# Lighter engine barriers and block exits, and a single up-front staging of the last token destinations for the expert output additions

A Trainium2 kernel in raw Bass, reviewed for correctness before it was run.

## The reference

~~~python
import numpy as np
import jax
import jax.numpy as jnp
def _softmax(x, axis=-1):
    return jax.nn.softmax(x, axis=axis)
def _gelu(x):
    return jax.nn.gelu(x, approximate=True)
def _silu(x):
    return jax.nn.silu(x)
def _sigmoid(x):
    return jax.nn.sigmoid(x)
def _layernorm(x, axis=-1, eps=1e-05):
    m = jnp.mean(x, axis=axis, keepdims=True)
    v = jnp.var(x, axis=axis, keepdims=True)
    return (x - m) / jnp.sqrt(v + eps)
def _scatter_add(tgt, idx, src, axis=0):
    return tgt.at[idx].add(src)
def _segment_sum(src, seg, n):
    return jax.ops.segment_sum(src, seg, n)
kernel_name = 'mk_gnn_ffn_d1_gnn_r8_21ac81'
def setup_inputs(seed: int=0):
    np.random.seed(seed)
    _w = jnp.asarray
    def _rec_inputs():
        import jax
        import jax.numpy as jnp
        _gk = jax.random.key(seed)
        x = -0.0003713 + 1 * jax.random.normal(jax.random.fold_in(_gk, 1), (6250, 256), jnp.float32)
        _s = jax.random.randint(jax.random.fold_in(_gk, 2), (100000,), 0, 6250, jnp.int32)
        _d = jax.random.randint(jax.random.fold_in(_gk, 3), (100000,), 0, 6250, jnp.int32)
        _loop = jnp.arange(6250, dtype=jnp.int32)
        src = jnp.concatenate([_s, _d, _loop])
        dst = jnp.concatenate([_d, _s, _loop])
        _o = jnp.argsort(dst, stable=True)
        src = src[_o]
        dst = dst[_o]
        return (x, src, dst)
    x, src, dst = _rec_inputs()
    def _L0_gnn_setup():
        import jax, jax.numpy as jnp
        import numpy as np
        N_NODES = 6250
        def _gcn_conv(x, W, b, src, dst, n):
            h = x @ W
            loop = jnp.arange(n, dtype=src.dtype)
            src_sl = jnp.concatenate([src, loop])
            dst_sl = jnp.concatenate([dst, loop])
            deg = jax.ops.segment_sum(jnp.ones_like(dst_sl, dtype=h.dtype), dst_sl, num_segments=n)
            dinv = jnp.where(deg > 0, jax.lax.rsqrt(deg), 0.0)
            norm = dinv[src_sl] * dinv[dst_sl]
            msgs = h[src_sl] * norm[:, None]
            out = jax.ops.segment_sum(msgs, dst_sl, num_segments=n)
            return out + b
        key = jax.random.key(seed)
        k0, k1, k2, k3 = jax.random.split(key, 4)
        d = 256
        E = 50000
        scale = 1.0 / np.sqrt(d)
        x = jax.random.normal(k0, (N_NODES, d), dtype=jnp.float32)
        edge_index = jax.random.randint(k1, (2, E), 0, N_NODES, dtype=jnp.int64)
        W1 = jax.random.normal(k2, (d, d), dtype=jnp.float32) * scale
        b1 = jnp.zeros((d,), dtype=jnp.float32)
        W2 = jax.random.normal(k3, (d, d), dtype=jnp.float32) * scale
        b2 = jnp.zeros((d,), dtype=jnp.float32)
        return {'x': x, 'edge_index': edge_index, 'W1': W1, 'b1': b1, 'W2': W2, 'b2': b2}
    _L0_gnn_all = _L0_gnn_setup()
    _L0_gnn_in = {k: v for k, v in _L0_gnn_all.items() if k in ('W1', 'b1', 'W2', 'b2')}
    del _L0_gnn_all
    def _L0_ffn_setup():
        import jax, jax.numpy as jnp
        import numpy as np
        TOP_K = 2
        LN_EPS = 1e-05
        key = jax.random.key(seed)
        ks = jax.random.split(key, 8)
        B, S, D, E, H = (16, 1024, 256, 8, 1024)
        x = jax.random.normal(ks[0], (B, S, D), dtype=jnp.float32)
        Wr = jax.random.normal(ks[1], (D, E), dtype=jnp.float32) * 0.1
        br = jnp.zeros((E,), dtype=jnp.float32)
        ln_g = jnp.ones((E, D), dtype=jnp.float32)
        ln_b = jnp.zeros((E, D), dtype=jnp.float32)
        W1 = jax.random.normal(ks[2], (E, D, H), dtype=jnp.float32) * (1.0 / np.sqrt(D))
        b1 = jnp.zeros((E, H), dtype=jnp.float32)
        W2 = jax.random.normal(ks[3], (E, H, D), dtype=jnp.float32) * (1.0 / np.sqrt(H))
        b2 = jnp.zeros((E, D), dtype=jnp.float32)
        return {'x': x, 'Wr': Wr, 'br': br, 'ln_g': ln_g, 'ln_b': ln_b, 'W1': W1, 'b1': b1, 'W2': W2, 'b2': b2}
    _L0_ffn_all = _L0_ffn_setup()
    _L0_ffn_in = {k: v for k, v in _L0_ffn_all.items() if k in ('Wr', 'br', 'ln_g', 'ln_b', 'W1', 'b1', 'W2', 'b2')}
    del _L0_ffn_all
    return {'x': x, 'src': src, 'dst': dst, 'L0_gnn_W1': _L0_gnn_in['W1'], 'L0_gnn_b1': _L0_gnn_in['b1'], 'L0_gnn_W2': _L0_gnn_in['W2'], 'L0_gnn_b2': _L0_gnn_in['b2'], 'L0_ffn_Wr': _L0_ffn_in['Wr'], 'L0_ffn_br': _L0_ffn_in['br'], 'L0_ffn_ln_g': _L0_ffn_in['ln_g'], 'L0_ffn_ln_b': _L0_ffn_in['ln_b'], 'L0_ffn_W1': _L0_ffn_in['W1'], 'L0_ffn_b1': _L0_ffn_in['b1'], 'L0_ffn_W2': _L0_ffn_in['W2'], 'L0_ffn_b2': _L0_ffn_in['b2']}
def reference(x, src, dst, L0_gnn_W1, L0_gnn_b1, L0_gnn_W2, L0_gnn_b2, L0_ffn_Wr, L0_ffn_br, L0_ffn_ln_g, L0_ffn_ln_b, L0_ffn_W1, L0_ffn_b1, L0_ffn_W2, L0_ffn_b2):
    import jax
    import jax.numpy as jnp
    def _L0_gnn_ref(x, edge_index, W1, b1, W2, b2):
        import jax, jax.numpy as jnp
        import numpy as np
        N_NODES = 6250
        def _gcn_conv(x, W, b, src, dst, n):
            h = x @ W
            loop = jnp.arange(n, dtype=src.dtype)
            src_sl = jnp.concatenate([src, loop])
            dst_sl = jnp.concatenate([dst, loop])
            deg = jax.ops.segment_sum(jnp.ones_like(dst_sl, dtype=h.dtype), dst_sl, num_segments=n)
            dinv = jnp.where(deg > 0, jax.lax.rsqrt(deg), 0.0)
            norm = dinv[src_sl] * dinv[dst_sl]
            msgs = h[src_sl] * norm[:, None]
            out = jax.ops.segment_sum(msgs, dst_sl, num_segments=n)
            return out + b
        src, dst = (edge_index[0], edge_index[1])
        h = _gcn_conv(x, W1, b1, src, dst, N_NODES)
        h = jax.nn.relu(h)
        h = _gcn_conv(h, W2, b2, src, dst, N_NODES)
        h = jax.nn.relu(h)
        return h
    def _L0_ffn_ref(x, Wr, br, ln_g, ln_b, W1, b1, W2, b2):
        import jax, jax.numpy as jnp
        import numpy as np
        TOP_K = 2
        LN_EPS = 1e-05
        B, S, D = x.shape
        N = B * S
        xt = x.reshape(N, D)
        logits = xt @ Wr + br
        probs = jax.nn.softmax(logits, axis=-1)
        top_p, top_idx = jax.lax.top_k(probs, TOP_K)
        weights = top_p / top_p.sum(axis=-1, keepdims=True)
        mu = xt.mean(axis=-1, keepdims=True)
        var = ((xt - mu) ** 2).mean(axis=-1, keepdims=True)
        xn = (xt - mu) * jax.lax.rsqrt(var + LN_EPS)
        xe = xn[None, :, :] * ln_g[:, None, :] + ln_b[:, None, :]
        h = jax.nn.gelu(jnp.einsum('end,edh->enh', xe, W1) + b1[:, None, :], approximate=False)
        y = jnp.einsum('enh,ehd->end', h, W2) + b2[:, None, :]
        y_tok = jnp.transpose(y, (1, 0, 2))
        sel = jnp.take_along_axis(y_tok, top_idx[:, :, None], axis=1)
        out = (weights[:, :, None] * sel).sum(axis=1)
        return out.reshape(B, S, D)
    edge_index = jnp.stack([src, dst])
    x = x + _L0_gnn_ref(_layernorm(x, axis=-1), edge_index, L0_gnn_W1, L0_gnn_b1, L0_gnn_W2, L0_gnn_b2)
    x = x + _L0_ffn_ref(_layernorm(x, axis=-1)[None], L0_ffn_Wr, L0_ffn_br, L0_ffn_ln_g, L0_ffn_ln_b, L0_ffn_W1, L0_ffn_b1, L0_ffn_W2, L0_ffn_b2)[0]
    return x
_drawn_inputs = setup_inputs
def setup_inputs(seed=0):
    import zlib
    import numpy as np
    out = dict(_drawn_inputs(seed))
    spreads = {'L0_gnn_b1': (0.0, 0.1),
     'L0_gnn_b2': (0.0, 0.1),
     'L0_ffn_br': (0.0, 0.1),
     'L0_ffn_ln_g': (1.0, 0.2),
     'L0_ffn_ln_b': (0.0, 0.1),
     'L0_ffn_b1': (0.0, 0.1),
     'L0_ffn_b2': (0.0, 0.1)}
    factors = {}
    for name, (base, spread) in spreads.items():
        noise = np.random.default_rng([zlib.crc32(name.encode()), seed]).standard_normal(out[name].shape)
        drawn = base * np.exp(spread * noise) if base else spread * noise
        out[name] = jnp.asarray(drawn.astype(out[name].dtype))
    for name, factor in factors.items():
        out[name] = (out[name] * factor).astype(out[name].dtype)
    return out
~~~

## The kernel before

This version passed the check below.

Parts that the change does not touch are left out, as marked.

~~~python
import math
from contextlib import ExitStack
import concourse.bass as bass
from concourse import mybir
P = 128
D = 256
KF = D // P
NODES = 6250
BLOCKS = -(-NODES // P)
PAD_NODES = BLOCKS * P
ROWS = PAD_NODES + P
EDGES = 206250
EDGE_TILES = -(-EDGES // P)
WIN = 8
WINS = PAD_NODES // WIN
EDGE_PAD = EDGE_TILES * P + 36 * P
BLOCK_WINS = P // WIN
CELLS = WIN * BLOCKS
ITEMS = EDGES // P + WINS
ITEM_COLS = -(-ITEMS // P)
EXPERTS = 8
HIDDEN = 1024
HB = HIDDEN // P
PAIR = 2 * P
ALL_TILES = (2 * PAD_NODES + EXPERTS * (P - 1)) // P
PAIRS = 48
SINGLES = ALL_TILES - 2 * PAIRS
UNITS = PAIRS + SINGLES
TOKEN_TILES = ALL_TILES + ALL_TILES % 2
EARLY = 28
EARLY_PAIRS = EARLY - EXPERTS
EARLY_TILES = 2 * EARLY_PAIRS
LATE_PAIRS = PAIRS - EARLY_PAIRS
LATE_UNITS = LATE_PAIRS + SINGLES
LATE_TILES = TOKEN_TILES - EARLY_TILES
NOWHERE = 16384
EPS = 1e-5
SCALE = 64.0
# ... lines 39 to 43 left out
ALU = mybir.AluOpType
ACT = mybir.ActivationFunctionType
AX = mybir.AxisListType
GRP = 13
GROUPS = EDGE_TILES // GRP
DIFFS = 6
HRING = 4
HTURNS = GROUPS // HRING
BANK = 512
RING = 4
U = 7
TURNS = BLOCKS // U
R = BLOCKS
LANES = 7
G = 3
ADJ_TURNS = BLOCKS
ADJ_ITEMS = ADJ_TURNS * R
BANKS = 4
COUNT_SCALE = 0.25
STEP = 2
BANK_ITEMS = 5
SPAN = BANK_ITEMS * STEP
BANKS_ALL = NODES // SPAN
COLS = -(-BANKS_ALL // P)
COL_ITEMS = BANK_ITEMS * P
ALL_ITEMS = COLS * COL_ITEMS
CELLS2 = STEP * BLOCKS
CHUNK = 4 * P
FOLDS = ((0, 2), (2, 4), (4, 5))
LANE_BANKS = 3
RING_BANKS = 4 * LANE_BANKS
SLOTS_R = RING_BANKS * BANK_ITEMS
SEEK_V = 3
FINE_V = 2
X_LOADS = 7
PAD_DST = 1 << 14
DENSE = 40
TAKEN = BLOCKS - DENSE
TAKE_MOST = 35
TAKE_LAST = 31
TAKES = [(g, j) for g in range(TAKEN) for j in range(TAKE_MOST if g < TAKEN - 1 else TAKE_LAST)]
TAKE_RING, TAKE_GROUP = 8, 5
TAKE_HOTS, HOT_LAG = 3, 10
ADJ_HALF, ADJ_RING = (BLOCKS + 1) // 2, 3
TAKE_GROUPS = -(-len(TAKES) // TAKE_GROUP)
TAKE_FROM, TAKE_END = 40, 505
TAKE_AT = [TAKE_FROM + i * (TAKE_END - TAKE_FROM) // len(TAKES) for i in range(len(TAKES))]
BANKS_D = DENSE * P // SPAN
COLS_D = BANKS_D // P
LAST = [(P * (b + 1) - 1) // SPAN for b in range(DENSE)]
FIRST_AT, FIRST_PARTS = 14, 6
assert FIRST_AT > LAST[0] + 1 and FIRST_AT + FIRST_PARTS < LAST[1] + BANKS
LAG_SUM, SUM_PARTS = 2, 10
LAG_COMBINE, LAG_HIGH, LAG_LOW = 12, 15, 28
X_EACH, X_RING = BLOCKS // X_LOADS, 2
XW_FIRST, XW_EACH = 17, 4
XW_LAST = XW_FIRST + (COLS - 1) * XW_EACH
LATE = BLOCKS - XW_LAST
LOW_LATER = 2
COL_BLOCKS = P * SPAN // P
PARTS = 5
ROW = D + EXPERTS
W_COLS = KF * HIDDEN
HELD = 4
W_GAP = 4
W_PLACES = EXPERTS + W_GAP
W_AT = [1 + (14 * i) // 5 for i in range(2 * EXPERTS)]
TOP_ENDS = (8, 16, 24, 28, 49)
EARLY_GROUPS = TOP_ENDS.index(EARLY) + 1
TOP_MOST = max(e - a for a, e in zip((0,) + TOP_ENDS, TOP_ENDS))
TOP_VALUE = 2048
VALUES = -(-PAD_NODES // TOP_VALUE)
EARLY_TURN, LATE_TURN, LIST_RING = 2, 3, 2
EARLY_TURNS, LATE_TURNS = EARLY // EARLY_TURN, -(-BLOCKS // LATE_TURN)
EARLY_VALUES = -(-EARLY * P // TOP_VALUE)
M = 4
PAIR_TURNS = PAIRS // M
UNIT_COLS = PAIRS + -(-SINGLES // M) * M + 2
assert EARLY % EARLY_TURN == 0 and EARLY_PAIRS % M == 0 and P * (2 * EARLY - 2 * EXPERTS) + 2 * EXPERTS >= PAIR * EARLY_PAIRS
assert (2 * (PAD_NODES - P * EARLY_PAIRS) + EXPERTS * (P - 1)) // P <= 2 * LATE_PAIRS + SINGLES <= LATE_TILES
assert SINGLES >= EXPERTS and 2 * M < SINGLES + 1 and SINGLES <= 2 * M + 1
POOL_HOLDS = 3 * M + 5
assert NODES % SPAN == 0 and BLOCKS % X_LOADS == 0 and P % STEP == 0 and COLS + 2 <= X_LOADS
assert KF * HIDDEN == HB * D and TOP_ENDS[-1] == BLOCKS and VALUES * LATE_TILES <= BANK
assert W_AT[-1] < BLOCKS - 4
assert GROUPS * GRP == EDGE_TILES and HTURNS * HRING == GROUPS and TURNS * U == BLOCKS
assert R % LANES == 0 and G < BANKS and ITEMS <= ADJ_ITEMS and ADJ_ITEMS <= ITEM_COLS * P and PAIR_TURNS * M == PAIRS
PLAN_PARTS, PLAN = [], 0
for _places in (range(0, 17), range(17, 33), range(33, R)):
# ... lines 133 to 135 left out
class Kernel:
# ... lines 137 to 139 left out
    def sb(self, name, shape, dt):
        return self.ctx.enter_context(self.nc.sbuf_tensor(name, shape, dt))
    def dr(self, name, shape, dt):
        return self.nc.dram_tensor(name, shape, dt, kind="Internal").ap()
def local(nc, st, tag=""):
    def banks(name, shape, dt):
        n = -(-shape[1] // BANK) * BANK
        return st.enter_context(nc.psum_tensor(name + tag, [P, n], dt))[0:shape[0], 0:shape[1]]
    sems = []
    def sem(name):
        sems.append(nc.alloc_semaphore(name + tag))
        return sems[-1]
    def give_back():
        nc.clear_and_free_semaphores(sems)
        nc.all_engine_barrier()
    st.callback(give_back)
    return lambda name, shape, dt: st.enter_context(nc.sbuf_tensor(name + tag, shape, dt)), banks, sem
def hold_waits(k, eng, place=0):
    if eng is k.nc.gpsimd:
        last = k.held_pool[:, POOL_HOLDS:]
        eng.tensor_tensor(k.held_pool[:, place:place + 1], last, last, ALU.add)
    else:
        eng.memset(k.held_dve[:], 0.0)
def since(u):
    return RING if u >= RING else U - max(v for v in range(U) if v % RING == u)
def bc(ap, shape):
    return ap.to_broadcast(shape)
def build_constants(k):
    nc = k.nc
# ... lines 169 to 200 left out
    k.rows1_out = k.nc.alloc_semaphore("rows1_out")
    k.adj_in = [k.nc.alloc_semaphore(f"adj_in{q}") for q in range(ADJ_RING)]
# ... lines 203 to 211 left out
ROW_ORDER = [r for n in range(BLOCKS) for r in rows_at(n)]
ROW_PLACE = {r: i for i, r in enumerate(ROW_ORDER)}
DONE = ([a + LAG_SUM + SUM_PARTS - 1 for a in LAST]
        + [max(n for n, (g, j) in zip(TAKE_AT, TAKES) if g == t) for t in range(TAKEN)])
DONE[0] = FIRST_AT + FIRST_PARTS - 1
ENDED = sorted(range(BLOCKS), key=lambda b: (DONE[b], b < DENSE))
PLACE = {b: i for i, b in enumerate(ENDED)}
# ... lines 219 to 269 left out
def build_layer_one(k, gst):
    nc = k.nc
    own = lambda name, shape, dt: gst.enter_context(nc.sbuf_tensor(name, shape, dt))
# ... lines 273 to 275 left out
    with ExitStack() as st:
# ... lines 277 to 355 left out
        took = x_even[:].bitcast(fp16)
        assert nc.sbuf_base <= k.oh_at, nc.sbuf_base - k.oh_at
        ps = st.enter_context(nc.psum_tensor("mp", [P, BANKS * BANK], fp32))
        ps_o = [pb(f"mp_o{q}", [P, 2 * D], fp32) for q in range(2)]
# ... lines 360 to 367 left out
        (cells_ready, lane_ready, cell_ready, bank_done, emptied, looped, summed, half, agg_ready, act_ready,
         hi2_done, lo2_done, w_summed, w_ready, xw_done, xw_ready) = (sem("m_" + x) for x in (
             "cells", "lane_oh", "cell_oh", "bank", "emptied", "looped", "summed", "half", "agg", "act", "hi2", "lo2",
             "w_summed", "w_ready", "xw", "xw_ready"))
        valued, starts_sum, starts_ready, taken_in, take_ready, take_hot, take_used, rows0_out = (sem("m_" + x) for x in (
            "valued", "starts_sum", "starts", "taken_in", "take", "take_hot", "take_used", "rows0_out"))
        took_in = [sem(f"m_took{r}") for r in range(TAKE_RING)]
        xt_in = [sem(f"m_xt_in{g}") for g in range(X_LOADS)]
        x_in = [sem(f"m_x_in{g}") for g in range(X_LOADS)]
        chunk_in = [sem(f"m_chunk{c}") for c in range(COLS)]
        got = [sem(f"m_got{c}") for c in range(COLS)]
        stored = [sem(f"m_stored{q}") for q in range(2)]
        block = st.enter_context(nc.Block())
        ps_n = ps[:, 0:COLS * SPAN]
        ps_l = ps[0:1, BANK:BANK + 1]
        ps_starts = ps[:, 3 * BANK:3 * BANK + TAKEN]
        def bank(n):
            return ps[:, (n % BANKS) * BANK:(n % BANKS + 1) * BANK]
        def slot(n):
            return n % RING_BANKS * BANK_ITEMS
        def ps_late(b):
            return (ps_x[0], ps_x[1], ps_o[1])[(b - XW_LAST) % 3][:, 0:D]
        def dst_blocks(n):
            return sorted({n * SPAN // P, (n * SPAN + SPAN - 1) // P})
        def turned(b):
            g, o = b // X_EACH, b % X_EACH * P
            return xs[:, g * X_EACH:(g + 1) * X_EACH, :].rearrange("p b d -> p (b d)").rearrange(
                "p (c n) -> p c n", c=KF)[:, :, o:o + P]
        def halves(ap):
            return ap.rearrange("p (c n) -> p c n", c=KF)
        def xw_between(c):
            return range(XW_FIRST + (c - 1) * XW_EACH, XW_FIRST + c * XW_EACH)
# ... lines 400 to 405 left out
        STEPS = max(DONE) + LAG_LOW + 1
# ... lines 407 to 485 left out
        def _(pool):
# ... lines 487 to 499 left out
            for c in range(COLS):
                pool.wait_ge(tiles_ready, 1 if c < SEEK_V else 2)
                pool.indirect_dma_start(
                    out=chunk[:, c, :], out_offset=None, in_=k.io["dst"].rearrange("(t e) -> t e", e=P),
                    in_offset=bass.IndirectOffsetOnAxis(ap=tile_i[:, c:c + 1], axis=0)).then_inc(chunk_in[c], 16)
            for c in range(COLS):
                pool.wait_ge(first_ready, c + 1)
                for j in range(BANK_ITEMS):
                    start = bass.IndirectOffsetOnAxis(ap=first_i[:, c, j:j + 1], axis=0)
                    pool.indirect_dma_start(out=edges[:, c, j, :], out_offset=None, in_=k.io["edges"], in_offset=start).then_inc(got[c], 16)
            pool.wait_ge(starts_ready, 2)
            for g in range(TAKEN):
# ... lines 512 to 518 left out
            def take(i):
# ... lines 520 to 522 left out
                pool.indirect_dma_start(out=took[:, r, :], out_offset=None, in_=k.rows_d[0],
                                        in_offset=bass.IndirectOffsetOnAxis(ap=k.take_src[:, i:i + 1], axis=0)).then_inc(took_in[r], 16)
            def together():
                takes = iter(range(len(TAKES)))
# ... lines 527 to 541 left out
        def _(dve):
# ... lines 543 to 709 left out
            def together():
                dve.wait_ge(b_in, 16)
                for n in range(STEPS):
                    if n < BANKS_D:
                        if n % LANE_BANKS == 0:
# ... lines 715 to 720 left out
                            for width, out, row, table, ready in ((P, oh_lane, k.lane_b, edge_lane, lane_ready),
                                                                  (CELLS2, oh_cell, cells, edge_cell, cell_ready)):
                                pairs = [P, items, width // 2, 2]
                                nc.vector.tensor_tensor(
                                    out[:, r:r + items].rearrange("p r (v t) -> p r v t", t=2),
                                    bc(row[:].rearrange("p (v t) -> p v t", t=2)[:, None, :, :], pairs),
                                    bc(table[:, at, :][:, :, None, :], pairs), ALU.is_equal).then_inc(ready, 1)
                    if n == 0:
                        dve.wait_ge(rooted, 1)
# ... lines 730 to 752 left out
        def _(pe):
# ... lines 754 to 797 left out
            for c in range(1, COLS):
                turn(c)
                count_below(c - 1)
                if c == 4:
                    pe.wait_ge(valued, TAKEN)
                    nc.tensor.matmul(ps_starts, k.ones[:], start_val[:], start=True, stop=True).then_inc(starts_sum, 1)
            pe.wait_ge(long_ready, 1)
            nc.tensor.matmul(ps_l, long_any[:], k.ones[:, 0:1], start=True, stop=True).then_inc(long_done, 1)
            count_below(COLS - 1).then_inc(le_ready, 1)
            pe.wait_ge(deg_ready, 1)
# ... lines 808 to 835 left out
            def take(i):
# ... lines 837 to 845 left out
                if i + 1 == len(TAKES) or TAKES[i + 1][0] > g:
                    nc.tensor.matmul(ps_sum(b), k.ident_h[:], k.rows[0][:, b, :], start=False, stop=True).then_inc(summed, 1)
            def together():
                pe.wait_ge(t_copied, copies(COLS - 1))
# ... lines 850 to 968 left out
def build_general_tables(k, gst):
    nc = k.nc
    own = lambda name, shape, dt: gst.enter_context(nc.sbuf_tensor(name, shape, dt))
# ... lines 972 to 977 left out
    with ExitStack() as st:
# ... lines 979 to 1013 left out
        ps_deg = pb("tp_deg", [P, BLOCKS], fp32)
        ps_tot = pb("tp_tot", [P, BLOCKS], fp32)
        ps_win = pb("tp_win", [ITEM_COLS, P], fp32)
        ps_t = [pb(f"tp_t{i}", [P, P], fp32) for i in range(4)]
        ps_in = pb("tp_in", [BLOCK_WINS, BLOCKS], fp32)
        (dst_in, lo_done, hi_done, groups_done, step, consts, deg_ready, tot_done, root_done, first_ready, first_out,
         all_in, tile_ready, win_ready, win_t_done, win_t_ready, row_out, row_in, lane_ready, cell_ready,
         t_done, t_copied, minus_ready, diff_ready) = (sem("t_" + x) for x in (
             "dst_in", "lo", "hi", "groups", "step", "consts", "deg", "tot", "root", "first", "first_out", "all_in",
             "tile", "win", "win_t", "win_tr", "row_out", "row_in", "lane", "cell", "t_done", "t_copied", "minus", "diff"))
        diff_used = sem("t_diff_used")
        got = [sem(f"t_got{i}") for i in range(4)]
        block = st.enter_context(nc.Block())
        @block.sync
        def _(sp):
            def apart():
                sp.dma_start(dst[:], k.io["dst"][0:EDGE_TILES * P].rearrange("(p c) -> p c", p=P)).then_inc(dst_in, 16)
                sp.wait_ge(first_ready, 1)
                with nc.allow_non_contiguous_dma(reason="one number per window"):
                    sp.dma_start(win_first[0].rearrange("(b m) -> m b", m=BLOCK_WINS), first_i[:]).then_inc(first_out, 16)
                sp.wait_ge(first_out, 16)
                sp.dma_start(all_i[:], win_first.to_broadcast([P, WINS])).then_inc(all_in, 16)
                sp.wait_ge(win_t_ready, 1)
                sp.dma_start(win_row_d, win_t[:]).then_inc(row_out, 16)
                sp.wait_ge(row_out, 16)
# ... lines 1039 to 1157 left out
        def _(pool):
            def apart():
# ... lines 1160 to 1165 left out
                for c in range(ITEM_COLS):
                    if c >= 4:
                        pool.wait_ge(cell_ready, c - 3)
                    for rows, name in ((rows_s, "src"), (rows_d, "dst")):
                        pool.indirect_dma_start(
                            out=rows[:, c % 4, :], out_offset=None, in_=k.io[name].rearrange("(t e) -> t e", e=P),
                            in_offset=bass.IndirectOffsetOnAxis(ap=tile_i[:, c:c + 1], axis=0)).then_inc(got[c % 4], 16)
            apart()
        @block.tensor
        def _(pe):
            def apart():
                def group(n, first=False, last=False):
                    for r in range(HRING):
# ... lines 1179 to 1185 left out
                        mm.then_inc(groups_done, 1)
                group(0, first=True)
                with nc.tensor.Fori(1, HTURNS - 1) as n:
                    group(n)
                group(HTURNS - 1, last=True)
                pe.wait_ge(deg_ready, 1)
                pe.wait_ge(consts, 2)
                nc.tensor.matmul(ps_in[:], below[:], deg[:], start=True, stop=True)
                nc.tensor.matmul(ps_tot[:], k.ones[:], deg[:], start=True, stop=True).then_inc(tot_done, 1)
                pe.wait_ge(win_ready, 1)
                nc.tensor.transpose(ps_win[:], win[:], k.ident[:]).then_inc(win_t_done, 1)
# ... lines 1197 to 1200 left out
                            pe.wait_ge(t_copied, 2 * c + j - 3)
                        nc.tensor.transpose(ps_t[(2 * c + j) % 4][:], rows[:, c % 4, :], k.ident[:]).then_inc(t_done, 1)
            apart()
def build_general_rows(k):
    nc = k.nc
    xs = k.rows[1][:].bitcast(fp32)
    with ExitStack() as st:
        sb, pb, sem = local(nc, st)
        stats = sb("g_stats", [P, BLOCKS, 6], fp32)
        mv = sb("g_mv", [P, BLOCKS, 2], fp32)
        rstd = sb("g_rstd", [P, BLOCKS], fp32)
        x_in, step, var_ready, root = (sem("g_" + x) for x in ("x_in", "step", "var", "root"))
        block = st.enter_context(nc.Block())
        @block.sync
        def _(sp):
            def apart():
                sp.dma_start(xs[:], k.io["x"].rearrange("(b p) d -> p b d", p=P)).then_inc(x_in, 16)
            apart()
        @block.vector
        def _(dve):
            count = [0]
            def link(ins):
                count[0] += 1
                ins.then_inc(step, 1)
                dve.wait_ge(step, count[0])
# ... lines 1226 to 1245 left out
def build_general_adjacency(k):
    nc = k.nc
    with ExitStack() as st:
        sb, pb, sem = local(nc, st)
        cells = sb("j_cells", [P, CELLS], fp16)
        cells_i = sb("j_cells_i", [P, CELLS], i32)
        oh_lane = sb("j_oh_lane", [P, R, P], fp16)
        oh_cell = sb("j_oh_cell", [P, R, CELLS], fp16)
        zeros = sb("j_zeros", [P, CELLS], fp16)
        counts = sb("j_counts", [P, 2, BLOCKS, P], fp16)
        ps = st.enter_context(nc.psum_tensor("jp", [P, BANKS * BANK], fp32))
        (iota_done, cells_ready, lane_ready, cell_ready, item_done, emptied, zeroed, block_ready, zeros_set, looped, held) = (
            sem("j_" + x) for x in ("iota", "cells", "lane", "cell", "item", "emptied", "zeroed", "block", "zeros", "looped", "held"))
        stored = [sem(f"j_stored{q}") for q in range(2)]
        block = st.enter_context(nc.Block())
        def bank(j):
            return ps[:, (j % BANKS) * BANK:(j % BANKS) * BANK + CELLS]
        @block.gpsimd
        def _(pool):
            nc.gpsimd.iota(cells_i[:].rearrange("p (h d) -> p h d", d=WIN), pattern=[[1, BLOCKS], [BLOCKS, WIN]], base=0,
                           channel_multiplier=0).then_inc(iota_done, 1)
            nc.gpsimd.memset(zeros[:], 0.0).then_inc(zeros_set, 1)
            def loop(i, q, uses, first):
                pool.wait_ge(block_ready, i + 1)
                if not (isinstance(i, int) and i == 0):
                    pool.wait_ge(held, i)
                last = k.held_pool[:, POOL_HOLDS:]
# ... lines 1273 to 1300 left out
        def _(pe):
            regs = [nc.tensor.alloc_register(f"j_plan{m}") for m in range(max(len(b) + len(w) for _, b, w in PLAN_PARTS))]
            def items(i, q, uses, first):
                for base, places, waits in PLAN_PARTS:
# ... lines 1305 to 1308 left out
                    for j, r in enumerate(places):
# ... lines 1310 to 1314 left out
                        nc.tensor.matmul(ps[:, bass.ds(banks[j], CELLS)], oh_lane[:, r, :], oh_cell[:, r, :],
                                         start=False, stop=True, skip_group_check=True).then_inc(item_done, 1)
            def apart():
                in_pairs(nc.tensor, BLOCKS, items)
# ... lines 1319 to 1355 left out
def build_general_layer(k):
    nc = k.nc
    with ExitStack() as st:
        sb_, pb_, sem_ = local(nc, st)
        sb, pb = (lambda name, shape, dt: sb_("s" + name, shape, dt)), (lambda name, shape, dt: pb_("s" + name, shape, dt))
        sem = lambda name: sem_("s" + name)
        w = sb("_w", [P, KF, D], fp32)
        brow = sb("_b", [P, D], fp32)
        adj = sb("_adj", [P, 2, BLOCKS * P], fp16)
        agg = sb("_agg", [P, 2, D], fp32)
        agg_t = sb("_agg_t", [P, 2, D], fp32)
        pre = sb("_pre", [P, 2, D], fp32)
        ps_o = [pb(f"p_o{i}", [P, 2 * D], fp32) for i in range(2)]
        ps_a = pb("p_a", [P, D], fp32)
        ps_h = pb("p_h", [P, D], fp32)
        w_in, summed, half, agg_ready, agg_t_done, agg_copied, h_done, pre_ready, act_ready, hi_done, lo_done = (
            sem("_" + s) for s in ("w_in", "summed", "half", "agg", "agg_t", "agg_copied", "h", "pre", "act", "hi", "lo"))
        adj_in = [sem(f"_adj_in{q}") for q in range(2)]
        block = st.enter_context(nc.Block())
        WEIGHTS = 32
        rows = k.rows[0]
        @block.sync
        def _(sp):
            def body():
                sp.dma_start(w[:], k.io["L0_gnn_W1"].rearrange("(c p) n -> p c n", p=P)).then_inc(w_in, 16)
                sp.dma_start(brow[:], k.io["L0_gnn_b1"][None, :].to_broadcast([P, D])).then_inc(w_in, 16)
                for b in range(BLOCKS):
                    q = b % 2
                    if b >= 2:
                        sp.wait_ge(summed, b - 1)
                    sp.dma_start(adj[:, q, :], k.adj[b]).then_inc(adj_in[q], 16)
# ... lines 1387 to 1467 left out
def layer_two(k, order, shared):
# ... lines 1469 to 1573 left out
    STEPS = 2
    WEIGHTS = 32
    LOADS = 2 * EXPERTS
    W_LAST = W_AT[-1]
    OUT = 2 * (EXPERTS - HELD)
# ... lines 1579 to 1599 left out
    def run_pool(pool):
# ... lines 1601 to 1610 left out
        def take(i):
# ... lines 1612 to 1617 left out
            pool.indirect_dma_start(out=took[:, r, :], out_offset=None, in_=k.rows_d[1],
                                    in_offset=bass.IndirectOffsetOnAxis(ap=k.take_src[:, i:i + 1], axis=0)).then_inc(took_in[r], 16)
        def list_constants():
            pool.wait_ge(w_out, 16 * OUT)
# ... lines 1622 to 1696 left out
    def run_pe(pe):
# ... lines 1698 to 1712 left out
        def take(o, i):
# ... lines 1714 to 1722 left out
            if i + 1 == len(TAKES) or TAKES[i + 1][0] > g:
                nc.tensor.matmul(ps_sum(o, b), k.ident_h[:], rows[:, b, :], start=False, stop=True).then_inc(summed, 1)
        def turn_over(b):
            pe.wait_ge(agg_ready, b + 1)
# ... lines 1727 to 1745 left out
        def list_sums(o):
            pe.wait_ge(both_ready, max(rank(o, n) for n in range(EARLY_GROUPS)) + 1)
            flat = k.both[:, 0:EARLY].rearrange("p b e -> p (b e)")
            nc.tensor.matmul(ps_tot, k.ones_h[:], flat, start=True, stop=True)
            nc.tensor.matmul(ps_in, k.tri_h[:], flat, start=True, stop=True).then_inc(pre_done, 1)
        def list_products(n):
            r = n % LIST_RING
# ... lines 1753 to 1852 left out
    def run_dve(dve):
# ... lines 1854 to 2007 left out
        def list_tokens():
# ... lines 2009 to 2012 left out
            chain(nc.vector.tensor_reduce(total[:], found[:].rearrange("p g t -> p t g"), AX.X, ALU.add))
            nc.vector.tensor_scalar(k.slot_token[:, 0:EARLY_TILES], total[:], -1.0, None, ALU.add).then_inc(listed, 1)
        linked = count[0]
        def program(o):
# ... lines 2017 to 2037 left out
            for slot in range(o.done[-1] + 1):
# ... lines 2039 to 2077 left out
                if slot == hots_at(o, EARLY_TURNS) + 3:
                    list_tokens()
            assert hots_at(o, EARLY_TURNS) + 3 < o.done[-1] - 6
            two.activate_last, two.score_last = (lambda: activate(BLOCKS - 1)), (lambda: logits(o, BLOCKS - 1))
            two.score_rest = lambda: logits(o, BLOCKS - 2, range(EXPERTS // 2, EXPERTS))
# ... lines 2083 to 2091 left out
def experts_part(k, o, two, shared):
    nc = k.nc
    SPLITS = ((0, 0), (0, 1), (1, 0))
    HBANKS = HB * PAIR // BANK
    PER_BANK = HB // HBANKS
    YR = 4
    sb, pb, sem = shared
    placed = lambda name, shape, dt, offset: nc.alloc_sbuf_tensor_at(name + k.tag, shape, dt, offset=offset)
    h32 = placed("f_h32", [P, HB, PAIR], fp32, k.first_at)
    hh = placed("f_hh", [P, 2, 2, HB, PAIR], fp16, k.first_at + HB * PAIR * 4)
    assert k.first_at + HB * PAIR * 4 * 3 <= k.took_at
    xg = placed("f_xg", [P, 2 * M, ROW], fp32, k.took_at)
    stage_at = k.took_at + 2 * M * ROW * 4
    stage = placed("f_stage", [P, 2 * M], i32, stage_at)
    to = placed("f_to", [P, 2 * M], i32, stage_at + 32)
    x32 = placed("f_x32", [P, 2, D], fp32, stage_at + 64)
    assert stage_at + 64 + 2 * D * 4 <= k.x2_at
    y = placed("f_y", [P, YR, D], fp32, k.x2_at)
    assert k.x2_at + YR * D * 4 <= k.brow_at
    weighted = placed("f_weighted", [P, YR, D], fp32, k.brow_at)
    assert k.brow_at + YR * D * 4 <= k.small_at
    k.late_end -= 2 * 2 * KF * PAIR * 2
    xt = placed("f_xt", [P, 2, 2, KF, PAIR], fp16, k.late_end)
    assert k.late_end >= k.ring_at + 2 * ADJ_HALF * P * 2
    ps_xs, ps_l = k.banks[6], k.banks[7]
    ps_x = [ps_xs[:, s * D:(s + 1) * D] for s in range(2)]
    ps_rank = ps_l[:, 0:BLOCKS * EXPERTS]
    ps_v = ps_l[:, 0:VALUES * LATE_TILES]
    late_at = [k.late_at, k.w_end]
    def late(name, shape, dt, region=0):
        o = late_at[region]
        n = math.prod(shape[1:]) * (2 if dt in (fp16, bf16) else 4)
        late_at[region] = o + -(-n // 32) * 32
        assert late_at[region] <= (k.late_end, k.top + BLOCKS * 2 * D * 2)[region], late_at
        return nc.alloc_sbuf_tensor_at(name + k.tag, shape, dt, offset=o)
    rank_all = late("l_ranks", [P, 3 * EXPERTS * BLOCKS], fp32)
# ... lines 2128 to 2187 left out
    def blocks_of(t):
        return range(t * LATE_TURN, min((t + 1) * LATE_TURN, BLOCKS))
    def tile_of(i):
        return 2 * PAIRS + i
    def unit_banks(u, b):
# ... lines 2193 to 2203 left out
    def run_pool(pool):
        def stage_tokens(n):
            nc.gpsimd.tensor_copy(stage[:], k.slot_token[:, bass.ds(n * (2 * M), 2 * M)]).then_inc(staged, 1)
            pool.wait_ge(staged, n + 1)
        def gathers(m, rows=k.xn_rows):
            for i in (2 * m, 2 * m + 1):
                pool.indirect_dma_start(
                    out=xg[:, i, :], out_offset=None, in_=rows,
                    in_offset=bass.IndirectOffsetOnAxis(ap=stage[:, i:i + 1], axis=0)).then_inc(got[i], 16)
        def additions(n, m, begun):
            for s in range(2):
                i = (2 * m + s) % (2 * M)
                pool.wait_ge(y_ready, done(n, m, s))
                if begun or s:
                    pool.wait_ge(added, n * (32 * M) + 16 * (2 * m + s))
                hold_waits(k, nc.gpsimd, 1 + M + i)
                pool.indirect_dma_start(
                    out=k.io["out"], out_offset=bass.IndirectOffsetOnAxis(ap=to[:, i:i + 1], axis=0),
                    in_=weighted[:, i % YR, :], in_offset=None, compute_op=ALU.add).then_inc(added, 16)
        def turn(n, first, last, early):
            for i in range(2 * M):
                pool.wait_ge(got[i], n * 16 + 16)
            if isinstance(n, int) and n == early_turns - 1:
                pool.wait_ge(listed, 1)
                pool.wait_ge(two.late_gates, 16)
                for q in range(2):
                    pool.wait_ge(two.xn_out[q], 16 * ((BLOCKS + 1 - q) // 2))
                hold_waits(k, nc.gpsimd, 0)
            stage_tokens(n + 1)
            for m in range(M):
                pool.wait_ge(x_t, done(n, m, 1))
                pool.wait_ge(gated, done(n, m, 1))
                hold_waits(k, nc.gpsimd, 1 + m)
                gathers(m, early_rows if early and n < early_turns - 1 else k.xn_rows)
                if first and m == 1:
# ... lines 2239 to 2244 left out
                if m == 0:
                    if not first:
                        pool.wait_ge(added, n * (32 * M))
                        hold_waits(k, nc.gpsimd, 1 + 3 * M)
                    nc.gpsimd.tensor_copy(to[:], k.slot_token[:, bass.ds(n * (2 * M), 2 * M)]).then_inc(to_staged, 1)
                    pool.wait_ge(to_staged, n + 1)
                    hold_waits(k, nc.gpsimd, 2 + 3 * M)
        def list_constants():
            nc.gpsimd.tensor_copy(tile_row[:], k.lane_f[:, 0:LATE_TILES])
# ... lines 2254 to 2261 left out
        if o.takes:
            pool.wait_ge(two.take_used, len(TAKES))
        hold_waits(k, nc.gpsimd, 3 * M + 3)
        stage_tokens(0)
        for q in range(2):
            pool.wait_ge(two.xn_out[q], 16 * ((o.place[EARLY - 1] + 2 - q) // 2))
        hold_waits(k, nc.gpsimd, 3 * M + 4)
        for m in range(M):
            gathers(m, early_rows)
        for q in range(2):
            pool.wait_ge(two.x2_out[q], 16 * ((BLOCKS + 1 - q) // 2))
        list_constants()
        every(nc.gpsimd, turn)
        additions(PAIR_TURNS - 1, M - 1, True)
        def addition(t):
            pool.wait_ge(y_ready, t + 1)
            pool.wait_ge(added, 16 * t)
            hold_waits(k, nc.gpsimd, 1 + M + t % (2 * M))
            pool.indirect_dma_start(
                out=k.io["out"], out_offset=bass.IndirectOffsetOnAxis(ap=to[:, t % (2 * M):t % (2 * M) + 1], axis=0),
                in_=weighted[:, t % YR, :], in_offset=None, compute_op=ALU.add).then_inc(added, 16)
        def destinations(a, e):
            pool.wait_ge(added, 16 * a)
            hold_waits(k, nc.gpsimd, 1 + 3 * M)
            nc.gpsimd.tensor_copy(to[:, 0:e - a], k.slot_token[:, a:e]).then_inc(to_staged, 1)
            pool.wait_ge(to_staged, PAIR_TURNS + 1 + (a - 2 * PAIRS) // (2 * M))
            hold_waits(k, nc.gpsimd, 2 + 3 * M)
        destinations(2 * PAIRS, 2 * PAIRS + 2 * M)
        end = ALL_TILES - 1
        pool.wait_ge(got[0], 16 * (PAIR_TURNS + 1))
        pool.wait_ge(x_t, end - 2 * M + 1)
        pool.wait_ge(gated, end - 2 * M + 1)
        hold_waits(k, nc.gpsimd, 0)
        nc.gpsimd.tensor_copy(stage[:, 0:1], k.slot_token[:, end:end + 1]).then_inc(staged, 1)
        pool.wait_ge(staged, PAIR_TURNS + 2)
        pool.indirect_dma_start(out=xg[:, 0, :], out_offset=None, in_=k.xn_rows,
                                in_offset=bass.IndirectOffsetOnAxis(ap=stage[:, 0:1], axis=0)).then_inc(got[0], 16)
        for i in range(SINGLES):
            if i == 2 * M:
                destinations(tile_of(i), tile_of(i) + 1)
            addition(tile_of(i))
        pool.wait_ge(added, 16 * ALL_TILES)
    def run_pe(pe):
        regs = registers(k, nc.tensor, "f_pe", M + 1)
        def transposes(n, m, begun):
            for s in range(2):
                i = (2 * m + s) % (2 * M)
                pe.wait_ge(got[i], n * 16 + (32 if m == M else 16))
                if begun:
                    pe.wait_ge(x_aff, done(n, m, 1, 1))
                for c in range(KF):
                    mm = nc.tensor.transpose(ps_x[s][:, c * P:(c + 1) * P], xg[:, i, c * P:(c + 1) * P], k.ident[:])
# ... lines 2314 to 2359 left out
        def list_sums(u):
            if u == 3:
                pe.wait_ge(two.both_ready, len(TOP_ENDS))
                nc.tensor.matmul(ps_rank, k.ones_h[:], k.both[:].rearrange("p b e -> p (b e)"), start=True,
                                 stop=True).then_inc(summed, 1)
            if u == 4:
                pe.wait_ge(tot_copied, 1)
                nc.tensor.matmul(ps_rank, k.tri_h[:], k.both[:].rearrange("p b e -> p (b e)"), start=True,
                                 stop=True).then_inc(summed, 1)
        def turn(n, first, last, early):
            ex = experts(nc.tensor, regs, n, k.pair_place, EXPERTS - 1 + W_GAP)
# ... lines 2371 to 2518 left out
    def run_dve(dve):
# ... lines 2520 to 2535 left out
        def result(n, m, ex, begun):
            for s in range(2):
                r = (2 * m + s) % YR
                dve.wait_ge(down, done(n, m, s))
                if begun:
                    dve.wait_ge(added, n * (32 * M) + 16 * (2 * m + s + 1 - YR))
                nc.vector.scalar_tensor_tensor(y[:, r, :], ps_y[s][:], 1.0 / SCALE,
                                               k.b2[:, bass.ds(ex, 1), :][:, 0, :], ALU.mult,
# ... lines 2544 to 2714 left out
        def result_single(i, ex):
            t = tile_of(i)
            dve.wait_ge(down, t + 1)
            dve.wait_ge(added, 16 * (t + 1 - YR))
            nc.vector.scalar_tensor_tensor(y[:, t % YR, :], ps_y[i % 2][:], 1.0 / SCALE, k.b2[:, bass.ds(ex, 1), :][:, 0, :],
                                           ALU.mult, ALU.add).then_inc(y_done, 1)
# ... lines 2721 to 2740 left out
def build(nc, io):
    with ExitStack() as ctx:
# ... lines 2743 to 2752 left out
        with nc.If(nc.snap(flag, min_val=0, max_val=1) > 0):
            build_rest(k, Order(True))
        with nc.Else():
            with ExitStack() as gst:
                k.rows[0] = gst.enter_context(nc.sbuf_tensor("rows0_general", [P, BLOCKS, 2 * D], fp16))
                assert nc.sbuf_base == rows_offset
                with ExitStack() as ust:
                    build_general_tables(k, ust)
# ... lines 2761 to 2764 left out
def build_rest(k, o):
    nc = k.nc
    k.tag = "" if o.takes else "_general"
    with ExitStack() as kst:
        kst.enter_context(nc.sbuf_tensor("w_held" + k.tag, [P, HELD, 4 * W_COLS], fp16))
        at = nc.sbuf_base - HELD * 4 * W_COLS * 2
        k.w = nc.alloc_sbuf_tensor_at("w" + k.tag, [P, W_PLACES, 2, 2, W_COLS], fp16, offset=at)
        k.b2 = nc.alloc_sbuf_tensor_at("b2" + k.tag, [P, EXPERTS, D], fp32, offset=k.ring_at)
        k.late_at = k.ring_at + EXPERTS * D * 4
        assert at + (HELD + 1 + W_GAP) * 4 * W_COLS * 2 >= k.late_at and at + W_PLACES * 4 * W_COLS * 2 <= k.top + BLOCKS * 2 * D * 2
        k.w_end = at + W_PLACES * 4 * W_COLS * 2
        k.back_at = k.late_end = at + (HELD + 1 + W_GAP) * 4 * W_COLS * 2
        with ExitStack() as st:
            shared = local(nc, st, k.tag)
            two = layer_two(k, o, shared)
            ffn = experts_part(k, o, two, shared)
            block = st.enter_context(nc.Block())
            @block.gpsimd
            def _(pool):
                two.pool(pool)
                ffn.pool(pool)
            @block.sync
            def _(sp):
                two.sp(sp)
            @block.tensor
            def _(pe):
                two.pe(pe)
                ffn.pe(pe)
            @block.scalar
# ... lines 2794 to 2800 left out
_INS = ["x", "src", "dst", "L0_gnn_W1", "L0_gnn_b1", "L0_gnn_W2", "L0_gnn_b2", "L0_ffn_Wr", "L0_ffn_br",
        "L0_ffn_ln_g", "L0_ffn_ln_b", "L0_ffn_W1", "L0_ffn_b1", "L0_ffn_W2", "L0_ffn_b2"]
def kernel(**inputs):
# ... lines 2804 to 2818 left out
    for n, a in arrays.items():
        ins[f"in_{n}_dram"] = a
        io[n] = nc.dram_tensor(f"in_{n}_dram", a.shape, _mybir.dt.from_np(a.dtype), kind="ExternalInput").ap()
    io["out"] = nc.dram_tensor("out_0_dram", (ROWS, D), _mybir.dt.float32, kind="ExternalOutput").ap()
# ... lines 2823 to 2826 left out
~~~

## The change

The change trims fixed synchronisation cost. Blocks leave without draining GpSimd, and the barrier after the semaphores are given back uses semaphores only. In the expert tail, the destination rows of all nine single tiles are staged at once: eight in `to` and the ninth in a new one-column tile `to_last`. The accumulating stores then run one after another without a second staging step in the middle.

~~~diff
--- before.py
+++ after.py
@@ -150,9 +150,9 @@
         sems.append(nc.alloc_semaphore(name + tag))
         return sems[-1]
     def give_back():
         nc.clear_and_free_semaphores(sems)
-        nc.all_engine_barrier()
+        nc.all_engine_barrier(sem_only=True)
     st.callback(give_back)
     return lambda name, shape, dt: st.enter_context(nc.sbuf_tensor(name + tag, shape, dt)), banks, sem
 def hold_waits(k, eng, place=0):
     if eng is k.nc.gpsimd:
@@ -376,9 +376,9 @@
         x_in = [sem(f"m_x_in{g}") for g in range(X_LOADS)]
         chunk_in = [sem(f"m_chunk{c}") for c in range(COLS)]
         got = [sem(f"m_got{c}") for c in range(COLS)]
         stored = [sem(f"m_stored{q}") for q in range(2)]
-        block = st.enter_context(nc.Block())
+        block = st.enter_context(nc.Block(no_gpsimd_drain=True))
         ps_n = ps[:, 0:COLS * SPAN]
         ps_l = ps[0:1, BANK:BANK + 1]
         ps_starts = ps[:, 3 * BANK:3 * BANK + TAKEN]
         def bank(n):
@@ -1022,9 +1022,9 @@
              "dst_in", "lo", "hi", "groups", "step", "consts", "deg", "tot", "root", "first", "first_out", "all_in",
              "tile", "win", "win_t", "win_tr", "row_out", "row_in", "lane", "cell", "t_done", "t_copied", "minus", "diff"))
         diff_used = sem("t_diff_used")
         got = [sem(f"t_got{i}") for i in range(4)]
-        block = st.enter_context(nc.Block())
+        block = st.enter_context(nc.Block(no_gpsimd_drain=True))
         @block.sync
         def _(sp):
             def apart():
                 sp.dma_start(dst[:], k.io["dst"][0:EDGE_TILES * P].rearrange("(p c) -> p c", p=P)).then_inc(dst_in, 16)
@@ -1209,9 +1209,9 @@
         stats = sb("g_stats", [P, BLOCKS, 6], fp32)
         mv = sb("g_mv", [P, BLOCKS, 2], fp32)
         rstd = sb("g_rstd", [P, BLOCKS], fp32)
         x_in, step, var_ready, root = (sem("g_" + x) for x in ("x_in", "step", "var", "root"))
-        block = st.enter_context(nc.Block())
+        block = st.enter_context(nc.Block(no_gpsimd_drain=True))
         @block.sync
         def _(sp):
             def apart():
                 sp.dma_start(xs[:], k.io["x"].rearrange("(b p) d -> p b d", p=P)).then_inc(x_in, 16)
@@ -1256,9 +1256,9 @@
         ps = st.enter_context(nc.psum_tensor("jp", [P, BANKS * BANK], fp32))
         (iota_done, cells_ready, lane_ready, cell_ready, item_done, emptied, zeroed, block_ready, zeros_set, looped, held) = (
             sem("j_" + x) for x in ("iota", "cells", "lane", "cell", "item", "emptied", "zeroed", "block", "zeros", "looped", "held"))
         stored = [sem(f"j_stored{q}") for q in range(2)]
-        block = st.enter_context(nc.Block())
+        block = st.enter_context(nc.Block(no_gpsimd_drain=True))
         def bank(j):
             return ps[:, (j % BANKS) * BANK:(j % BANKS) * BANK + CELLS]
         @block.gpsimd
         def _(pool):
@@ -1370,9 +1370,9 @@
         ps_h = pb("p_h", [P, D], fp32)
         w_in, summed, half, agg_ready, agg_t_done, agg_copied, h_done, pre_ready, act_ready, hi_done, lo_done = (
             sem("_" + s) for s in ("w_in", "summed", "half", "agg", "agg_t", "agg_copied", "h", "pre", "act", "hi", "lo"))
         adj_in = [sem(f"_adj_in{q}") for q in range(2)]
-        block = st.enter_context(nc.Block())
+        block = st.enter_context(nc.Block(no_gpsimd_drain=True))
         WEIGHTS = 32
         rows = k.rows[0]
         @block.sync
         def _(sp):
@@ -2104,9 +2104,10 @@
     stage_at = k.took_at + 2 * M * ROW * 4
     stage = placed("f_stage", [P, 2 * M], i32, stage_at)
     to = placed("f_to", [P, 2 * M], i32, stage_at + 32)
     x32 = placed("f_x32", [P, 2, D], fp32, stage_at + 64)
-    assert stage_at + 64 + 2 * D * 4 <= k.x2_at
+    to_last = placed("f_to_last", [P, 1], i32, stage_at + 64 + 2 * D * 4)
+    assert stage_at + 64 + 2 * D * 4 + 32 <= k.x2_at
     y = placed("f_y", [P, YR, D], fp32, k.x2_at)
     assert k.x2_at + YR * D * 4 <= k.brow_at
     weighted = placed("f_weighted", [P, YR, D], fp32, k.brow_at)
     assert k.brow_at + YR * D * 4 <= k.small_at
@@ -2273,22 +2274,22 @@
         list_constants()
         every(nc.gpsimd, turn)
         additions(PAIR_TURNS - 1, M - 1, True)
         def addition(t):
+            at = to_last[:, 0:1] if t == ALL_TILES - 1 else to[:, t % (2 * M):t % (2 * M) + 1]
             pool.wait_ge(y_ready, t + 1)
             pool.wait_ge(added, 16 * t)
             hold_waits(k, nc.gpsimd, 1 + M + t % (2 * M))
             pool.indirect_dma_start(
-                out=k.io["out"], out_offset=bass.IndirectOffsetOnAxis(ap=to[:, t % (2 * M):t % (2 * M) + 1], axis=0),
+                out=k.io["out"], out_offset=bass.IndirectOffsetOnAxis(ap=at, axis=0),
                 in_=weighted[:, t % YR, :], in_offset=None, compute_op=ALU.add).then_inc(added, 16)
-        def destinations(a, e):
-            pool.wait_ge(added, 16 * a)
-            hold_waits(k, nc.gpsimd, 1 + 3 * M)
-            nc.gpsimd.tensor_copy(to[:, 0:e - a], k.slot_token[:, a:e]).then_inc(to_staged, 1)
-            pool.wait_ge(to_staged, PAIR_TURNS + 1 + (a - 2 * PAIRS) // (2 * M))
-            hold_waits(k, nc.gpsimd, 2 + 3 * M)
-        destinations(2 * PAIRS, 2 * PAIRS + 2 * M)
         end = ALL_TILES - 1
+        pool.wait_ge(added, 16 * 2 * PAIRS)
+        hold_waits(k, nc.gpsimd, 1 + 3 * M)
+        nc.gpsimd.tensor_copy(to[:], k.slot_token[:, 2 * PAIRS:2 * PAIRS + 2 * M]).then_inc(to_staged, 1)
+        nc.gpsimd.tensor_copy(to_last[:], k.slot_token[:, end:end + 1]).then_inc(to_staged, 1)
+        pool.wait_ge(to_staged, PAIR_TURNS + 2)
+        hold_waits(k, nc.gpsimd, 2 + 3 * M)
         pool.wait_ge(got[0], 16 * (PAIR_TURNS + 1))
         pool.wait_ge(x_t, end - 2 * M + 1)
         pool.wait_ge(gated, end - 2 * M + 1)
         hold_waits(k, nc.gpsimd, 0)
@@ -2296,10 +2297,8 @@
         pool.wait_ge(staged, PAIR_TURNS + 2)
         pool.indirect_dma_start(out=xg[:, 0, :], out_offset=None, in_=k.xn_rows,
                                 in_offset=bass.IndirectOffsetOnAxis(ap=stage[:, 0:1], axis=0)).then_inc(got[0], 16)
         for i in range(SINGLES):
-            if i == 2 * M:
-                destinations(tile_of(i), tile_of(i) + 1)
             addition(tile_of(i))
         pool.wait_ge(added, 16 * ALL_TILES)
     def run_pe(pe):
         regs = registers(k, nc.tensor, "f_pe", M + 1)
@@ -2777,9 +2776,9 @@
         with ExitStack() as st:
             shared = local(nc, st, k.tag)
             two = layer_two(k, o, shared)
             ffn = experts_part(k, o, two, shared)
-            block = st.enter_context(nc.Block())
+            block = st.enter_context(nc.Block(no_gpsimd_drain=True))
             @block.gpsimd
             def _(pool):
                 two.pool(pool)
                 ffn.pool(pool)
~~~

## The check

The check is the build for the chip, then a run in the instruction-level simulator with its race detector on. The run must end, and the outputs must be finite and agree with the reference within bounds. The ways it can end:

A. it passes
B. a data race: two accesses to the same memory (SBUF, PSUM or DRAM) that nothing orders, a PSUM bank conflict among them
C. a semaphore race: a wait that different increments can meet, or an increment or clear that is not ordered with a wait and can change what the wait sees
D. deadlock or hang: instructions wait on each other for ever, whether the build finds the cycle, the simulator stops, or the run times out
E. NaN or inf turns up in an output or on the way
F. wrong values: finite, but they differ from the reference by more than the check allows
G. a read of memory that was never written or still holds another tile's data, or an access out of bounds
H. the build refuses the kernel: no space, an operand or instruction that the hardware rules do not allow, or a check of the builder such as low-precision accumulation
I. the chip stops the program with an error

## The review, before the run

**Numbers.** `ALL_TILES` = (12544 + 1016) // 128 = 105, `PAIRS` = 48, `SINGLES` = 9, `M` = 4, `PAIR_TURNS` = 12. The tail additions are t = 96..104.

**Semaphore counts in the tail (safe).**
- `to_staged` gets one increment per turn, 12 in all, and the two new copies make 14. `pool.wait_ge(to_staged, PAIR_TURNS + 2)` therefore needs both copies.
- `staged` gets 1 + 12 + 1 = 14, which matches its wait.
- `added` still climbs by 16 per addition. Each addition waits for `16 * t`, and the last wait is 16 * 105.

**Data of the tail (safe).**
- `to` is rewritten after `pool.wait_ge(added, 16 * 2 * PAIRS)`, so no addition still reads it.
- `to_last` is written once and read once.
- For t = 104, `at` selects `to_last`; t = 96..103 select columns 0..7.
- Column 104 of `slot_token` was already read at this point of the tail for `stage`, so it exists.
- `to_last` sits just past `x32`, on a 32-byte step, and the assert was widened by 32. The slack below `k.x2_at` is not visible, which leaves a small build risk.

**Write places of the dummy Pool instructions (the place to trust least).** `hold_waits` on Pool writes `k.held_pool[:, place:place + 1]` and carries no semaphore. Two things show that Pool writes to the same bytes need an explicit wait:
- The places are kept distinct, with `POOL_HOLDS = 3 * M + 5`.
- The adjacency loop guards its own hold with `pool.wait_ge(held, i)`.

For DVE, by contrast, `hold_waits` has one `held_dve` without places, but no call of it passes DVE. The Trainium skill's GPSIMD page says consecutive Pool instructions are not a barrier between the Q7 cores and that an instruction's completion gates whatever waits on its semaphore but does not hold back the next Pool instruction.

Inside the turns each place is used once per turn. The `staged` self-wait in `stage_tokens` falls between two uses.

In the tail, `addition(t)` uses `1 + M + t % (2 * M)`:
- t = 96 writes place 5, t = 97 place 6, and so on to t = 103 at place 12.
- t = 104 writes place 5 again, since 104 % 8 = 0.

Before the change, `destinations(tile_of(i), tile_of(i) + 1)` ran at `i == 2 * M`. Its copy incremented `to_staged` and Pool waited for it, which proved that the hold of t = 96 had finished.

That copy has moved ahead of the loop. The last self-waits are now `to_staged` and `staged`, both before t = 96. Between the two writes of place 5, Pool waits only on `y_ready` and `added`.

`y_ready` says nothing about a Pool write. `added` is raised by DMAs issued after the hold, but issuing a DMA does not show that an earlier Pool instruction has completed. The kernel itself waits on `staged` or `to_staged` before a DMA reads what Pool wrote. The two writes of `held_pool[:, 5:6]` therefore look unordered to a race detector. The dummy values are equal, so the output would not change.

The remaining doubt is whether the detector accepts same-engine write-after-write on Pool over the same partitions.

**Block exits without the Pool drain.** Visible Pool increments in the expert part are all waited for before the end, and `pool.wait_ge(added, 16 * ALL_TILES)` covers the last DMA. In the adjacency block the last `held` increment may have no visible waiter. That block lies in the `Else` branch, which the drawn inputs probably do not take. Pool's last work in layer one is partly hidden, so an increment there that is unordered with the clear is possible but less likely.

**Barrier with `sem_only=True`.** It follows the clear, and the block's own exit still joins the engines before it. No cycle of waits appears.

**PSUM and numerics.** No bank, shape, dtype or arithmetic changes. The accumulating stores stay serialised through `added`, so finite and equal values are expected.

Chances: A 0.28, B 0.56, C 0.08, D 0.02, E 0.005, F 0.01, G 0.01, H 0.03, I 0.005.

Forecast: B.

## The result

The version failed with a data race.

~~~text
RaceCondition: Single-core race (core 0)
WRITE(held_pool) without proper synchronization with prior op WRITE(held_pool) which is Pool instruction #1141, but this WRITE is only synchronized with Pool instructions through #1139.
Prior Instruction I-13606 :  PL TensorTensor wait:S[f_added]>=1536 out=[dt.float32@held_pool_set+5:[[18, 1], [1, 1]]] in=[dt.float32@held_pool_set+17:[[18, 1], [1, 1]], dt.float32@held_pool_set+17:[[18, 1], [1, 1]]] op=AluOpType.add 
Current Instruction I-13654 :  PL TensorTensor wait:S[f_added]>=1664 out=[dt.float32@held_pool_set+5:[[18, 1], [1, 1]]] in=[dt.float32@held_pool_set+17:[[18, 1], [1, 1]], dt.float32@held_pool_set+17:[[18, 1], [1, 1]]] op=AluOpType.add 
~~~

## The repair

A later version passed the same check. Against the failing version:

~~~diff
--- before.py
+++ after.py
@@ -2272,19 +2272,19 @@
         for q in range(2):
             pool.wait_ge(two.x2_out[q], 16 * ((BLOCKS + 1 - q) // 2))
         list_constants()
         every(nc.gpsimd, turn)
         additions(PAIR_TURNS - 1, M - 1, True)
         def addition(t):
             at = to_last[:, 0:1] if t == ALL_TILES - 1 else to[:, t % (2 * M):t % (2 * M) + 1]
             pool.wait_ge(y_ready, t + 1)
             pool.wait_ge(added, 16 * t)
-            hold_waits(k, nc.gpsimd, 1 + M + t % (2 * M))
+            hold_waits(k, nc.gpsimd, 3 * M + 3 if t == ALL_TILES - 1 else 1 + M + t % (2 * M))
             pool.indirect_dma_start(
                 out=k.io["out"], out_offset=bass.IndirectOffsetOnAxis(ap=at, axis=0),
                 in_=weighted[:, t % YR, :], in_offset=None, compute_op=ALU.add).then_inc(added, 16)
         end = ALL_TILES - 1
         pool.wait_ge(added, 16 * 2 * PAIRS)
         hold_waits(k, nc.gpsimd, 1 + 3 * M)
         nc.gpsimd.tensor_copy(to[:], k.slot_token[:, 2 * PAIRS:2 * PAIRS + 2 * M]).then_inc(to_staged, 1)
         nc.gpsimd.tensor_copy(to_last[:], k.slot_token[:, end:end + 1]).then_inc(to_staged, 1)
         pool.wait_ge(to_staged, PAIR_TURNS + 2)
~~~

## Why

**The fault.** The tail runs nine single-tile additions, t = 96 to 104. Each one first issues a dummy Pool write at place `1 + M + t % (2 * M)`. With `M = 4` that is place `5 + t % 8`, so there are eight places for nine uses.

- t = 96 writes place 5, because 96 % 8 = 0.
- t = 97 to 103 write places 6 to 12.
- t = 104 writes place 5 again, because 104 % 8 = 0.

The message names exactly this pair. `S[f_added]>=1536` is 16 * 96, so the prior instruction is the hold of t = 96. `S[f_added]>=1664` is 16 * 104, so the current one is the hold of t = 104. Both write `held_pool_set+5`.

**What ordered them before.** The passing version called `destinations(tile_of(i), tile_of(i) + 1)` when `i == 2 * M`, just before t = 104. That call put a Pool `tensor_copy` with `.then_inc(to_staged, 1)` after the hold of t = 96. Pool then waited for `to_staged` to reach 12 + 1 + (104 - 96) // 8 = 14. That wait proved that Pool had completed everything up to the copy, the hold of t = 96 included.

**What the change removed.** The copy of the ninth destination now goes to `to_last`, ahead of the loop, and the wait `pool.wait_ge(to_staged, PAIR_TURNS + 2)` went with it. The data movement is right, but the wait had also been the completion check for place 5. After the change, Pool's last waits on its own compute instructions are that one and `pool.wait_ge(staged, PAIR_TURNS + 2)`, and both precede t = 96.

Inside the loop only `y_ready` and `added` are waited for. The current instruction does wait for `added` at 1664, yet the tool counts it as synchronised only through Pool #1139, while the prior write is #1141. So a DMA completion on `added` did not count as proof that the earlier Pool compute write had finished.

In the visible code, the copy into `stage` and then the gather into `xg` stand just before the hold of t = 96. That would fit #1139, #1140 and #1141, but the message does not name the first two.

**The repair.** One line differs. The hold of t = 104 goes to place `3 * M + 3` = 15 and the other eight keep places 5 to 12. No two tail additions now share a byte.

Place 15 has one earlier visible use, the hold before `stage_tokens(0)`. The copy in `stage_tokens(0)` follows that hold, and Pool waits on `staged` after it, so the use is long proven finished. Place 15 is below `POOL_HOLDS` = 17, so it does not touch the input column.

This removes the overlap itself, so it is a cure for the reported race. It adds no wait and keeps the single staging step.

**What the repair kept.** The repair leaves `no_gpsimd_drain=True`, `sem_only=True`, `to_last`, the merged staging and its counts as they were, and that version passed the same check. None of them showed a fault of its own under this check; the merged staging mattered through the wait it took out of the loop.

**Not settled.** The run stopped at its first race. Putting back, between the holds of t = 96 and t = 104, a Pool compute instruction that increments a semaphore and a Pool wait for that increment should also order the two writes (not run on this version).

## On a chip

Harm on a chip is unlikely, and nothing was run on one. By the code both writes add the same input column and no visible line reads place 5; the printed access pattern covers one partition, and the Trainium skill's GPSIMD page gives each partition to one Q7 core, which starts its next instruction after finishing its share of the last. The checker objects because no semaphore proves the first write complete.

## The review in hindsight

The forecast of B was right, down to the buffer, the place and the two trips. The deciding step was to list the hold places by number, see that t = 104 returns to place 5 after t = 96, and ask which self-wait still lay between them once `destinations(tile_of(i), tile_of(i) + 1)` had moved. Ruling out `added` as proof that a Pool write has completed closed the case, and the message confirms it.

One support was weaker than it was made to look. The review cited the rule that consecutive Pool instructions are not a barrier between Q7 cores. The hazard that rule describes is one core reading what another wrote, whereas these are two writes of the same column in one partition; the part about the completion semaphore does apply. The better evidence, which the review also gave, was the kernel's own code: the separate places of `held_pool` and `pool.wait_ge(held, i)` in the adjacency loop.

The 0.28 left on a pass rested on doubt about same-engine writes on Pool. Those two habits of the code, already listed in the review, could have lowered it further.

## What to carry to other kernels

When a step inside a loop is moved out or merged, list everything its semaphore wait proved, not only the data it staged; a wait on an engine's own copy may also be what allows a scratch slot to be used again. Count slots against uses over the whole stretch between two such waits: here there were eight places and nine uses. Do not take the completion of a DMA that the engine issued as proof that its earlier compute write has finished, since the race detector did not.
